# A change to a kernel

A Trainium2 kernel in raw Bass. Each change is traced through the code before it is run; then its result is given, and at the end why.

## The inputs

The reference program's inputs, by name, type and shape:

~~~text
x: float32 [8, 512, 256]
ctx_1024: float32 [8, 1024, 256]
mask_BxSxS2_bk0: bool [8, 512, 1024]
L0_xattn_w_q: float32 [256, 256]
L0_xattn_w_k: float32 [256, 256]
L0_xattn_w_v: float32 [256, 256]
L0_xattn_w_o: float32 [256, 256]
L0_ffn_w_router: float32 [256]
L0_ffn_W_qkv: float32 [768, 256]
L0_ffn_W_out: float32 [256, 256]
L0_ffn_g1: float32 [256]
L0_ffn_g2: float32 [256]
L0_ffn_W1: float32 [682, 256]
L0_ffn_W2: float32 [682, 256]
L0_ffn_W3: float32 [256, 682]
~~~

## The kernel

This version passes the check below. Parts that the changes do not touch are left out, as marked.

~~~python
from contextlib import ExitStack
import concourse.bass as bass
from concourse import mybir
P = 128
B = 8
S = 512
SK = 1024
D = 256
H = 16
HD = D // H
HV = HD + 1
KC = D // P
QT = S // P
KT = SK // P
WORDS = SK // 4
M2 = 2
H8 = H // M2
# ... lines 18 to 20 left out
N_PAIR = 3
CAP = 128
DFF = 682
FT = 6
# ... lines 25 to 28 left out
F32 = mybir.dt.float32
BF16 = mybir.dt.bfloat16
U8 = mybir.dt.uint8
I32 = mybir.dt.int32
ALU = mybir.AluOpType
ACT = mybir.ActivationFunctionType
# ... lines 35 to 41 stand in the diff
           ("P", "V0", 4, True), ("P", "K10", 5, False), ("F", "spread", 6, False), ("P", "K11:0", 7, False), ("P", "K11:1", 8, False),
           ("P", "xT0", 9, False), ("P", "xT1", 10, False), ("F", "gather", 11, False), ("P", "V1", 12, False),
           ("F", "hidT", 13, False), ("F", "kq", 14, False), ("F", "v", 15, False),
           ("F", "fs", FS_STEP, False), ("P", "Q0:0", 17, False), ("P", "Q0:1", 18, False), ("F", "pv", 19, False),
           ("P", "V2", 20, False), ("F", "wout", 21, False), ("P", "V3", 22, False), ("F", "hid2T", 23, False),
           ("F", "u0", 24, False), ("F", "w0", 25, False), ("F", "u1", 26, False), ("F", "w1", 27, False),
           ("F", "down:0", 28, False), ("F", "down:1", 29, False), ("P", "Q1:0", 30, False), ("P", "Q1:1", 31, False)]
ACT_SLOT = [("P", "K00", 0), ("P", "K01", 1), ("P", "K10", 5), ("F", "spread", 6), ("P", "K11", 8), ("P", "xT0", 9),
            ("P", "xT1", 10), ("F", "hidT", 13), ("F", "v", 15), ("F", "fs", FS_STEP), ("P", "differ", 21),
            ("F", "hid2T", 23), ("F", "u0", 24), ("F", "u1", 26)]
DVE_ORDER = [("A", "norm3"), ("F", "wo0"), ("F", "wo1"), ("P", "V0"), ("F", "y"), ("P", "stats"), ("P", "xn"), ("F", "rank0"),
             ("N", "norm0"), ("F", "rank1"), ("F", "rank2"), ("F", "rank3"), ("F", "gather"), ("P", "V1"), ("F", "base"),
             ("F", "kq"), ("N", "norm1"), ("P", "Q0"), ("F", "pv"), ("P", "V2"), ("F", "wout"), ("P", "V3"),
             ("N", "norm2"), ("F", "u0"), ("F", "w0"), ("F", "u1"), ("F", "w1"), ("F", "down"), ("P", "Q1")]
PE_SLOT_0 = [("I", "valid", 0, False), ("I", "V0", 0, False), ("I", "V1", 1, False), ("I", "K10", 2, False),
             ("I", "V2", 3, False), ("I", "K11", 4, False), ("I", "V3", 5, False), ("I", "Q1", 6, False), ("P", "K00", 8, False), ("P", "K01", 9, False),
             ("P", "K10", 10, False), ("P", "K11", 11, False), ("P", "V0", 12, False), ("P", "V1", 13, False),
             ("P", "xT0", 15, False), ("P", "xT1", 17, False), ("P", "V2", 18, False), ("P", "Q0", 19, False),
             ("P", "V3", 21, False), ("P", "Q1", 23, False)]
ACT_SLOT_0 = [("I", "K10", 2), ("I", "K11", 4), ("P", "K00", 8), ("P", "K01", 9), ("P", "K10", 10), ("P", "K11", 11),
              ("P", "xT0", 15), ("P", "xT1", 17), ("P", "differ", 20)]
# ... lines 63 to 75 stand in the diff
              "pv", "wout", "hid2T", "u0", "w0", "u1", "w1", "down"]
ACT_FFN_MAX = ["spread", "hidT", "v", "exp0", "exp1", "pT0", "pT1", "pT2", "pT3", "hid2T", "u0", "u1"]
DVE_FFN_MAX = ["wo0", "wo1", "y", "rank0", "rank1", "rank2", "rank3", "gather", "base", "kq", "sc0", "sc1", "soft0", "sc2", "sc3", "soft1",
               "pv", "wout", "u0", "w0", "u1", "w1", "down"]
POOL_FFN_MAX = ["var", "rms0", "rms1", "add"]
def program(nc, io, out):
    with ExitStack() as top:
        sb = lambda name, shape, dt=F32: top.enter_context(nc.sbuf_tensor(name, shape, dt))
        sem = lambda name: top.enter_context(nc.semaphore(name))
        pair_bank = [top.enter_context(nc.psum_tensor(f"pair_bank{i}", [P, 2, 512], F32)) for i in range(N_PAIR)]
        o_bank = top.enter_context(nc.psum_tensor("o_bank", [P, 512], F32))
        m_bank = top.enter_context(nc.psum_tensor("m_bank", [P, 512], F32))
        bank = [pair_bank[i // 2][:, i % 2] for i in range(2 * N_PAIR)] + [o_bank[:], m_bank[:]]
        ident = sb("ident", [P, P])
        ones_col = sb("ones_col", [P, 1])
        iota_r = sb("iota_r", [P, CAP])
        before = sb("before", [P, QT, S], BF16)
        block_of = sb("block_of", [P, H8])
        parity = sb("parity", [P, 2])
        causal = sb("causal", [P, CAP])
        neg_half = sb("neg_half", [P, QT])
        wq, wk, wv = (sb(n, [P, KC, D]) for n in ("wq_sb", "wk_sb", "wv_sb"))
        wo = sb("wo", [P, KC, D])
        wqkv = sb("wqkv", [P, KC, 3 * D])
        wout = sb("wout", [P, KC, D])
        w1, w2 = (sb(n, [P, KC, FT * P]) for n in ("w1", "w2"))
        w3 = sb("w3", [P, FT, D])
        wr_b, g1_b, g2_b = (sb(n, [P, D]) for n in ("wr_b", "g1_b", "g2_b"))
        valid = sb("valid", [P, B, KT])
        all_valid = sb("all_valid", [P, KT])
        ctx_in = sb("ctx_in", [P, KC, SK])
# ... lines 107 to 109 left out
        k_sb = [sb(f"k_sb{i}", [P, M2, SK]) for i in range(2)]
        q_sb = [sb(f"q_sb{i}", [P, M2, 2, S]) for i in range(2)]
# ... lines 112 to 120 left out
        o_t = sb("o_t", [P, KC, S])
        inv_all = sb("inv_all", [P, B * G, S // 32])
        x1 = sb("x1", [P, QT, D])
# ... lines 124 to 127 left out
        base = sb("base", [P, QT, D])
        stats2 = sb("stats2", [P, QT, 6])
        mv2 = sb("mv2", [P, QT, 2])
        veps2, rstd2 = sb("veps2", [P, QT]), sb("rstd2", [P, QT])
        score, rank = sb("score", [P, QT]), sb("rank", [P, QT, 2])
        all_scores = sb("all_scores", [P, S])
        ties = [sb(f"ties{i}", [P, S]) for i in range(2)]
# ... lines 135 to 140 left out
        hid_t = sb("hid_t", [P, KC, CAP])
        hid2_t = sb("hid2_t", [P, KC, CAP])
        k_f = sb("k_f", [P, M2, CAP])
        q_f = sb("q_f", [P, M2, 2, CAP])
# ... lines 145 to 166 left out
        bank_free = [sem(f"bank_free{i}") for i in range(8)]
        done = {n: sem(f"{n}_done") for n in (
            "K", "V", "xT", "Q", "wo", "spread", "gather", "hidT", "kq", "v", "sc", "pT", "pv", "wout", "hid2T", "u",
            "w", "down", "flag")}
        s_ready, s_free = [sem(f"s_ready{i}") for i in range(N_PAIR)], [sem(f"s_free{i}") for i in range(N_PAIR)]
        o_ready, o_free, o_t_ready = sem("o_ready"), sem("o_free"), sem("o_t_ready")
        xres_in, x1_free = sem("xres_in"), sem("x1_free")
        var2_ready, rstd2_ready = sem("var2_ready"), sem("rstd2_ready")
        score_ready, all_ready, sel_ready, added, add_done = (
            sem("score_ready"), sem("all_ready"), sem("sel_ready"), sem("added"), sem("add_done"))
        ms_ready, rms_ready, hid_ready, hidT_sb = sem("ms_ready"), sem("rms_ready"), sem("hid_ready"), sem("hidT_sb")
        v_s_ready, kq_sb, pf_ready, pf_causal = sem("v_s_ready"), sem("kq_sb"), sem("pf_ready"), sem("pf_causal")
# ... lines 179 to 181 left out
        base_ready, base_stored, checks_ready = sem("base_ready"), sem("base_stored"), sem("checks_ready")
# ... lines 183 to 191 left out
        def load_residual(sp, b):
            sp.wait_ge(x1_free, 1)
            sp.sem_inc(x1_free, -1)
            sp.dma_start(x1[:], io["x"][b].rearrange("(t p) d -> p t d", p=P)).then_inc(xres_in, 16)
# ... lines 196 to 199 left out
        def store(sp, b):
            sp.wait_ge(base_ready, 1)
            sp.sem_inc(base_ready, -1)
            sp.dma_start(out[b].rearrange("(t p) d -> p t d", p=P), base[:]).then_inc(base_stored, 16)
# ... lines 204 to 208 left out
        def product(dst, pairs, begins=True, ends=True):
            for n, (a, c) in enumerate(pairs):
                for j in strips:
                    last = nc.tensor.matmul(dst[j], a[:, j], c, start=(begins and n == 0),
                                            stop=(ends and n == len(pairs) - 1))
            return last
        def share(part, n):
            return range(n) if part is None else range(part * n // 2, (part + 1) * n // 2)
        def spare_products(n, dst):
            for k in range(n):
                last = nc.tensor.matmul(dst, before[:, 0, 0:P], before[:, 1], start=True, stop=True)
            return last
        def take_bank(pe, i):
            pe.wait_ge(bank_free[i], 1)
            pe.sem_inc(bank_free[i], -1)
            return bank[i]
        def pe_project(pe, stage, i, part=None):
            if stage[0] == "K":
# ... lines 227 to 230 left out
                dst = bank[i] if part == 1 else take_bank(pe, i)
                last = product(dst, [(wk[:, c, m * P:(m + 1) * P], ctx_in[:, c, half * 512:(half + 1) * 512])
                                     for c in share(part, KC)], part != 1, part != 0)
                if part != 0:
                    last.then_inc(done["K"], 1)
            elif stage[0] == "V":
                n = int(stage[1])
                dst = take_bank(pe, i)
                for e in range(2):
                    t = 2 * n + e
                    last = product(dst[:, e * D:(e + 1) * D],
                                   [(ctx_in[:, c, t * P:(t + 1) * P], wv[:, c, :]) for c in range(KC)])
                last.then_inc(done["V"], 1)
            elif stage[0:2] == "xT":
# ... lines 245 to 248 left out
                dst = take_bank(pe, i)
                transposes(dst, [xn[:, t, c * P:(c + 1) * P] for t in range(QT)]).then_inc(done["xT"], 1)
            elif stage[0] == "Q":
                m = int(stage[1])
                if m == 0 and part != 1:
                    pe.wait_ge(xT_sb, 2)
                    pe.sem_inc(xT_sb, -2)
                dst = bank[i] if part == 1 else take_bank(pe, i)
                last = product(dst, [(wq[:, c, m * P:(m + 1) * P], xn_t[:, c]) for c in share(part, KC)], part != 1, part != 0)
# ... lines 258 to 264 stand in the diff
                    pe.sem_inc(o_t_ready, -2)
                dst = take_bank(pe, i)
                for e in range(2):
                    t = 2 * pr + e
                    last = product(dst[:, e * D:(e + 1) * D], [(o_t[:, m, t * P:(t + 1) * P], wo[:, m]) for m in range(M2)])
                last.then_inc(done["wo"], 1)
            elif stage == "spread":
                pe.wait_ge(score_ready, 1)
                pe.sem_inc(score_ready, -1)
                dst = take_bank(pe, i)
                transposes(dst, [score[:, t:t + 1].broadcast_to([P, P]) for t in range(QT)]).then_inc(done["spread"], 1)
            elif stage == "gather":
                pe.wait_ge(sel_ready, 1)
                pe.sem_inc(sel_ready, -1)
                dst = take_bank(pe, i)
                product(dst[:, 0:D + 1], [(sel[:, t], y_tok[:, t]) for t in range(QT)]).then_inc(done["gather"], 1)
            elif stage == "hidT":
                pe.wait_ge(hid_ready, 1)
# ... lines 283 to 288 stand in the diff
                dst = take_bank(pe, i)
                for n, first in enumerate((D, D + P, 0, P)):
                    last = product(dst[:, n * CAP:(n + 1) * CAP],
                                   [(wqkv[:, c, first:first + P], hid_t[:, c]) for c in range(KC)])
                last.then_inc(done["kq"], 1)
            elif stage == "v":
                dst = take_bank(pe, i)
                product(dst[:, 0:D], [(hid_t[:, c], wqkv[:, c, 2 * D:3 * D]) for c in range(KC)]).then_inc(done["v"], 1)
            elif stage == "pv":
# ... lines 298 to 301 left out
                dst = take_bank(pe, i)
                for g in range(G):
                    m, par = g // 2, g % 2
                    for r in range(HG):
                        h = H8 * m + 2 * r + par
                        last = nc.tensor.matmul(dst[32 * r:32 * r + 32, g * CAP:(g + 1) * CAP], v_s[:, HV * h:HV * h + 32], p_head(h),
                                                start=True, stop=True)
                last.then_inc(done["pv"], 1)
            elif stage == "wout":
                pe.wait_ge(os_ready, 1)
                pe.sem_inc(os_ready, -1)
                dst = take_bank(pe, i)
                product(dst[:, 0:D], [(os_t[:, m], wout[:, m]) for m in range(M2)]).then_inc(done["wout"], 1)
            elif stage == "hid2T":
                pe.wait_ge(hid2_ready, 1)
                pe.sem_inc(hid2_ready, -1)
                dst = take_bank(pe, i)
                transposes(dst, [x_res[:, c * P:(c + 1) * P] for c in range(KC)]).then_inc(done["hid2T"], 1)
            elif stage in ("u0", "u1", "w0", "w1"):
                r = int(stage[1])
                if stage == "u0":
                    pe.wait_ge(hid2T_sb, 1)
                    pe.sem_inc(hid2T_sb, -1)
                w = w1 if stage[0] == "u" else w2
                dst = take_bank(pe, i)
                for f in range(3):
                    last = product(dst[:, f * P:(f + 1) * P],
                                   [(w[:, c, (3 * r + f) * P:(3 * r + f + 1) * P], hid2_t[:, c]) for c in range(KC)])
# ... lines 330 to 337 left out
            elif stage == "flag":
# ... lines 339 to 341 left out
                nc.tensor.matmul(bank[i][0:1, 0:3], ones_col[:], checks[:], start=True, stop=True).then_inc(done["flag"], 1)
# ... lines 343 to 345 left out
        def query_tile(b, s, r):
            m, par = s // KT // 2, s // KT % 2
            return q_sb[b % 2][32 * r:32 * r + 32, m, par, :]
        def ring(b, s, e, after=0):
            n = STEPS * b + s + max(b - 1, 0) + (b > 0 and s > FS_STEP) + after
            return (2 * n + e) % N_PAIR
        def pe_ffn_scores(pe, b, s):
            pe.wait_ge(kq_sb, 1)
            pe.sem_inc(kq_sb, -1)
# ... lines 355 to 404 left out
        def act_project(act, stage, b, i):
            if stage[0] == "K":
# ... lines 407 to 409 left out
                nc.scalar.activation(k_sb[b % 2][:, m, half * 512:(half + 1) * 512], bank[i], ACT.Copy
                                     ).then_inc(bank_free[i], 1)
                act.drain().then_inc(k_sb_ready, 1)
            elif stage[0:2] == "xT":
# ... lines 414 to 416 left out
                nc.scalar.activation(xn_t[:, c], bank[i], ACT.Copy).then_inc(bank_free[i], 1)
# ... lines 418 to 423 left out
        def act_ffn(act, stage, i):
            if stage == "spread":
                act.wait_ge(done["spread"], 1)
                act.sem_inc(done["spread"], -1)
                nc.scalar.activation(all_scores[:], bank[i], ACT.Copy).then_inc(bank_free[i], 1)
                act.drain().then_inc(all_ready, 1)
            elif stage == "hidT":
                act.wait_ge(done["hidT"], 1)
                act.sem_inc(done["hidT"], -1)
                nc.scalar.activation(hid_t[:], bank[i][:, 0:D].rearrange("p (c k) -> p c k", c=KC), ACT.Copy
                                     ).then_inc(bank_free[i], 1)
                act.drain().then_inc(hidT_sb, 1)
            elif stage == "v":
                act.wait_ge(done["v"], 1)
                act.sem_inc(done["v"], -1)
                nc.scalar.activation(by_head(v_s[:])[:, :, 0:HD], bank[i][:, 0:D].rearrange("p (h d) -> p h d", h=H), ACT.Copy
                                     ).then_inc(bank_free[i], 1)
                act.drain().then_inc(v_s_ready, 1)
            elif stage == "hid2T":
                act.wait_ge(done["hid2T"], 1)
                act.sem_inc(done["hid2T"], -1)
                nc.scalar.activation(hid2_t[:], bank[i][:, 0:D].rearrange("p (c k) -> p c k", c=KC), ACT.Copy
                                     ).then_inc(bank_free[i], 1)
                act.drain().then_inc(hid2T_sb, 1)
            elif stage in ("u0", "u1"):
# ... lines 449 to 453 left out
                nc.scalar.activation(half_tanh[r][:], bank[i][:, 0:3 * P], ACT.Tanh, scale=0.5).then_inc(tanh_ready, 1)
# ... lines 455 to 463 left out
        def dve_norm(dve, b, g):
            m, par = g // 2, g % 2
            dve.wait_ge(o_ready, 1)
            dve.sem_inc(o_ready, -1)
            nc.vector.transpose(o_blk[:], o_bank[:]).then_inc(o_free, 1)
# ... lines 469 to 474 left out
            if par == 1:
                dve.drain()
                nc.vector.transpose(o_t[:, m], o_nrm[:]).then_inc(o_t_ready, 1)
        def dve_project(dve, stage, b, i, ok, general=False):
            if stage == "stats":
# ... lines 480 to 484 left out
                for t in range(QT):
                    nc.vector.bn_aggr(mv[:, t], stats[:, t])
                dve.drain().then_inc(var_ready, 1)
            elif stage == "xn":
                dve.wait_ge(rstd_ready, 1)
                dve.sem_inc(rstd_ready, -1)
                if general:
                    nc.vector.tensor_tensor(rstd[:], rstd[:], has_key[:], ALU.mult)
                    dve.drain()
                for t in range(QT):
                    nc.vector.tensor_scalar(xn[:, t], x_in[:, t], mv[:, t, 0:1], rstd[:, t:t + 1],
                                            ALU.subtract, ALU.mult)
                dve.drain().then_inc(xn_ready, 1)
                dve.drain().then_inc(x_free, 1)
            elif stage[0] == "V":
# ... lines 500 to 505 left out
                for e in range(2):
                    t = 2 * n + e
                    last = nc.vector.tensor_scalar(by_head(va[b % 2][:, t])[:, :, 0:HD],
                                                   bank[i][:, e * D:(e + 1) * D].rearrange("p (h d) -> p h d", h=H),
                                                   ok[:, t:t + 1], None, ALU.mult)
                last.then_inc(bank_free[i], 1)
# ... lines 512 to 514 left out
            elif stage[0] == "Q":
# ... lines 516 to 518 left out
                for par in range(2):
                    last = nc.vector.tensor_scalar(q_sb[b % 2][:, m, par], bank[i], parity[:, par:par + 1], None, ALU.mult)
                last.then_inc(bank_free[i], 1)
                dve.drain().then_inc(q_sb_ready, 1)
        def square_sum(dve, src, col):
            nc.vector.scalar_tensor_tensor(out=squares[:], in0=src, scalar=1.0, in1=src, op0=ALU.mult, op1=ALU.mult,
                                           accum_out=ms[:, col:col + 1])
            dve.drain().then_inc(ms_ready, 1)
# ... lines 527 to 533 stand in the diff
                    dve.sem_inc(xres_in, -16)
                dve.wait_ge(done["wo"], 1)
                dve.sem_inc(done["wo"], -1)
                nc.vector.tensor_tensor(x1[:, 2 * pr:2 * pr + 2], x1[:, 2 * pr:2 * pr + 2],
                                        bank[i].rearrange("p (t d) -> p t d", t=2), ALU.add).then_inc(bank_free[i], 1)
                dve.drain()
                for t in (2 * pr, 2 * pr + 1):
                    nc.vector.bn_stats(stats2[:, t], x1[:, t])
                if pr == 1:
                    dve.drain()
                    for t in range(QT):
                        nc.vector.bn_aggr(mv2[:, t], stats2[:, t])
                    dve.drain().then_inc(var2_ready, 1)
            elif stage == "y":
                dve.wait_ge(rstd2_ready, 1)
                dve.sem_inc(rstd2_ready, -1)
                for t in range(QT):
                    nc.vector.tensor_scalar(y[:, t], x1[:, t], mv2[:, t, 0:1], rstd2[:, t:t + 1], ALU.subtract, ALU.mult)
                dve.drain()
                for t in range(QT):
                    unused = ties[t // 2][:, (t % 2) * D:(t % 2 + 1) * D]
                    nc.vector.scalar_tensor_tensor(out=unused, in0=y[:, t], scalar=1.0, in1=wr_b[:], op0=ALU.mult,
                                                   op1=ALU.mult, accum_out=score[:, t:t + 1])
# ... lines 557 to 570 stand in the diff
                    select(t - 1)
                if t == QT - 1:
# ... lines 573 to 578 stand in the diff
                nc.vector.tensor_copy(x_sel[:], bank[i][:, 0:D])
                dve.drain()
                square_sum(dve, x_sel[:], 0)
                dve.wait_ge(add_done, 1)
                dve.sem_inc(add_done, -1)
                nc.vector.tensor_scalar(row_of[:], bank[i][:, D:D + 1], float(S - 1), first_row[:], ALU.min, ALU.add
                                        ).then_inc(bank_free[i], 1)
                dve.drain()
                nc.vector.tensor_scalar(first_row[:], first_row[:], float(S), None, ALU.add)
                dve.wait_ge(rms_ready, 1)
                dve.sem_inc(rms_ready, -1)
                nc.vector.scalar_tensor_tensor(out=hid[:], in0=x_sel[:], scalar=ms[:, 0:1], in1=g1_b[:],
                                               op0=ALU.mult, op1=ALU.mult).then_inc(hid_ready, 1)
            elif stage == "base":
# ... lines 593 to 598 stand in the diff
                nc.vector.tensor_copy(k_f[:], bank[i][:, 0:D].rearrange("p (m k) -> p m k", m=M2))
                for par in range(2):
                    last = nc.vector.tensor_scalar(q_f[:, :, par], bank[i][:, D:2 * D].rearrange("p (m k) -> p m k", m=M2),
                                                   parity[:, par:par + 1], None, ALU.mult)
                last.then_inc(bank_free[i], 1)
                dve.drain().then_inc(kq_sb, 1)
            elif stage == "pv":
                dve.wait_ge(done["pv"], 1)
                dve.sem_inc(done["pv"], -1)
                nc.vector.transpose(o_blk[:], bank[i]).then_inc(bank_free[i], 1)
# ... lines 609 to 611 left out
                sums = o_blk[:].rearrange("p (m a c r) -> p m a c r", m=M2, a=2, r=32)
                inv = inv_f[:, b].rearrange("p (m a c) -> p m a c", m=M2, a=2)
                for par in range(2):
                    nc.vector.tensor_tensor(f_nrm[:, :, :, par * HD:(par + 1) * HD], sums[:, :, par, :, 0:HD],
                                            inv[:, :, par].unsqueeze(3).broadcast_to([P, M2, QT, HD]), ALU.mult)
# ... lines 617 to 619 left out
            elif stage == "wout":
                dve.wait_ge(done["wout"], 1)
                dve.sem_inc(done["wout"], -1)
                nc.vector.tensor_tensor(x_res[:], x_sel[:], bank[i][:, 0:D], ALU.add)
                dve.drain()
                square_sum(dve, x_res[:], 2)
                nc.vector.tensor_copy(att[:], bank[i][:, 0:D]).then_inc(bank_free[i], 1)
                dve.wait_ge(rms_ready, 1)
                dve.sem_inc(rms_ready, -1)
                nc.vector.scalar_tensor_tensor(out=x_res[:], in0=x_res[:], scalar=ms[:, 2:3], in1=g2_b[:],
                                               op0=ALU.mult, op1=ALU.mult).then_inc(hid2_ready, 1)
            elif stage in ("u0", "u1"):
# ... lines 632 to 634 left out
                nc.vector.scalar_tensor_tensor(out=silu2[r][:], in0=half_tanh[r][:], scalar=1.0, in1=bank[i][:, 0:3 * P],
                                               op0=ALU.add, op1=ALU.mult).then_inc(bank_free[i], 1)
                dve.drain().then_inc(tanh_free, 1)
            elif stage in ("w0", "w1"):
# ... lines 639 to 641 left out
                nc.vector.scalar_tensor_tensor(out=gate[:, 3 * r:3 * r + 3].rearrange("p f k -> p (f k)"), in0=bank[i][:, 0:3 * P],
                                               scalar=0.5, in1=silu2[r][:], op0=ALU.mult, op1=ALU.mult
                                               ).then_inc(bank_free[i], 1)
                dve.drain().then_inc(gate_ready, 1)
            elif stage == "check":
                nc.vector.tensor_scalar(ties[0][:, 0:B * S // 32], inv_f[:].rearrange("p b c -> p (b c)"), DEN_LOW, None,
                                        ALU.is_ge)
                dve.drain()
                nc.vector.scalar_tensor_tensor(out=ties[0][:, 0:B * S // 32], in0=inv_f[:].rearrange("p b c -> p (b c)"),
                                               scalar=DEN_HIGH, in1=ties[0][:, 0:B * S // 32], op0=ALU.is_le, op1=ALU.mult,
                                               accum_out=checks[:, 2:3])
                dve.drain().then_inc(checks_ready, 1)
            elif stage == "down":
                dve.wait_ge(done["down"], 1)
                dve.sem_inc(done["down"], -1)
                nc.vector.tensor_tensor(att[:], att[:], bank[i][:, 0:D], ALU.add).then_inc(bank_free[i], 1)
                dve.drain().then_inc(delta_ready, 1)
        def pool_project(pool, stage):
            if stage == "var":
                pool.wait_ge(var_ready, 1)
                pool.sem_inc(var_ready, -1)
                nc.gpsimd.tensor_scalar(veps[:], mv[:, :, 1], LN_EPS, None, ALU.add)
                pool.drain()
                nc.gpsimd.tensor_tensor(rstd[:], veps[:], neg_half[:], ALU.pow).then_inc(rstd_ready, 1)
            elif stage == "differ":
                pool.wait_ge(mask_ready, 32)
                pool.sem_inc(mask_ready, -32)
                first = mask_row[:].bitcast(I32)
                for t in range(QT):
                    last = nc.gpsimd.tensor_tensor(mask_words[:, t * WORDS:(t + 1) * WORDS], mask_words[:, t * WORDS:(t + 1) * WORDS],
                                                   first, ALU.subtract)
                last.then_inc(differ_ready, 1)
        def pool_ffn(pool, stage, n=None):
            if stage == "var":
                pool.wait_ge(var2_ready, 1)
                pool.sem_inc(var2_ready, -1)
                nc.gpsimd.tensor_scalar(veps2[:], mv2[:, :, 1], LN_EPS, None, ALU.add)
                pool.drain()
                nc.gpsimd.tensor_tensor(rstd2[:], veps2[:], neg_half[:], ALU.pow).then_inc(rstd2_ready, 1)
            elif stage == "causal":
                for e in range(2):
                    pool.wait_ge(pf_ready, 1)
                    pool.sem_inc(pf_ready, -1)
                    half = p_f[:, 2 * e:2 * e + 2].rearrange("p r m a k -> p (r m a) k")
                    last = nc.gpsimd.affine_select(out=half, in_=half, compare_op=ALU.is_ge, fill=0.0, base=0,
# ... lines 687 to 700 stand in the diff
                pool.sem_inc(ms_ready, -1)
                nc.gpsimd.tensor_scalar(ms[:, col + 1:col + 2], ms[:, col:col + 1], 1.0 / D, RMS_EPS, ALU.mult, ALU.add)
                pool.drain()
                nc.gpsimd.tensor_tensor(ms[:, col:col + 1], ms[:, col + 1:col + 2], neg_half[:, 0:1], ALU.pow
                                        ).then_inc(rms_ready, 1)
# ... lines 706 to 708 left out
        with ExitStack() as ctx:
# ... lines 710 to 716 left out
            def _(sp):
# ... lines 718 to 734 left out
                sp.dma_start(wo[:], io["woT"].rearrange("(c p) n -> p c n", p=P)).then_inc(w_in["ffn_w"], 16)
                sp.dma_start(wqkv[:], io["wqkvT"].rearrange("(c p) n -> p c n", p=P)).then_inc(w_in["ffn_w"], 16)
                sp.dma_start(wout[:], io["woutT"].rearrange("(c p) n -> p c n", p=P)).then_inc(w_in["ffn_w"], 16)
                sp.dma_start(w1[:, :, 0:DFF], io["w1T"].rearrange("(c p) n -> p c n", p=P)).then_inc(w_in["ffn_w"], 16)
# ... lines 739 to 743 left out
                for dst, name in ((wr_b, "w_router"), (g1_b, "g1"), (g2_b, "g2")):
                    sp.dma_start(dst[:], io[name].partition_broadcast(P)).then_inc(w_in["ffn_w"], 16)
                for b in range(B):
                    if b + 2 < B:
                        load_x(sp, b + 2)
                    if b > 0:
                        load_residual(sp, b)
                        store(sp, b - 1)
                    if b + 1 < B:
                        load_mask_and_row(b + 1)
# ... lines 754 to 760 stand in the diff
                nc.gpsimd.memset(before[:], 1.0).then_inc(before_set, 1)
                nc.gpsimd.memset(ident[:], 0.0)
                nc.gpsimd.memset(neg_half[:], -0.5)
                nc.gpsimd.memset(causal[:], 0.0)
                nc.gpsimd.memset(block_of[:], 1.0)
# ... lines 766 to 769 left out
                nc.gpsimd.affine_select(out=ident[:], in_=ident[:], compare_op=ALU.not_equal, fill=1.0, base=0,
                                        pattern=[[-1, P]], channel_multiplier=1)
                nc.gpsimd.affine_select(out=block_of[:], in_=block_of[:], compare_op=ALU.is_ge, fill=0.0,
                                        base=0, pattern=[[-HD, H8]], channel_multiplier=1)
                pool.drain()
                nc.gpsimd.affine_select(out=block_of[:], in_=block_of[:], compare_op=ALU.is_gt, fill=0.0,
                                        base=HD, pattern=[[HD, H8]], channel_multiplier=-1)
                pool.drain().then_inc(consts, 1)
                pool_project(pool, "var")
                nc.gpsimd.memset(w1[:, :, DFF:], 0.0)
# ... lines 780 to 784 left out
                nc.gpsimd.iota(y_tok[:, :, D], pattern=[[P, QT]], base=0, channel_multiplier=1,
                               allow_small_or_imprecise_dtypes=True)
                nc.gpsimd.iota(iota_r[:], pattern=[[1, CAP]], base=0, channel_multiplier=0,
                               allow_small_or_imprecise_dtypes=True)
                pool.wait_ge(spare_done, 1)
                for t in range(QT):
                    nc.gpsimd.affine_select(out=before[:, t], in_=before[:, t], compare_op=ALU.is_gt, fill=0.0,
                                            base=t * P, pattern=[[-1, S]], channel_multiplier=1)
                nc.gpsimd.affine_select(out=causal[:], in_=causal[:], compare_op=ALU.is_ge, fill=-1e30,
                                        base=0, pattern=[[-1, CAP]], channel_multiplier=1)
# ... lines 795 to 805 left out
            def _(act):
# ... lines 807 to 825 left out
                act_project(act, "differ", B - 1, MISC)
                for stage in ACT_FFN:
                    if stage == "fs":
                        act_ffn_scores(act, B - 1, STEPS - 1)
                    else:
                        act_ffn(act, stage, BANK_LAST[stage])
            @block.vector
            def _(dve):
                for s in bank_free:
# ... lines 835 to 840 left out
                dve.sem_inc(add_done, 1)
                nc.vector.memset(first_row[:], 0.0)
                dve_project(dve, "stats", 0, MISC, None)
                dve.wait_ge(consts, 1)
                nc.vector.tensor_reduce(parity[:], block_of[:].rearrange("p (h a) -> p a h", a=2), op=ALU.add, axis=AX.X)
                dve_project(dve, "xn", 0, MISC, None)
                dve_project(dve, "Q0", 0, BANK_FIRST["Q0"], None)
                dve.wait_ge(w_in["rows"], 16 * B)
                nc.vector.tensor_scalar(rows[:], rows_u8[:], -1.0, 1.0, ALU.mult, ALU.add).then_inc(valid_ready, 1)
                dve.wait_ge(valid_t, 1)
                nc.vector.tensor_copy(valid[:].rearrange("p b t -> p (b t)"), bank[BANK_FIRST["valid"]][:, 0:B * KT]
                                      ).then_inc(bank_free[BANK_FIRST["valid"]], 1)
                dve.drain()
                for b in range(B):
# ... lines 855 to 857 left out
                    for stage, kind in slots(b, DVE_ORDER if b > 0 else DVE_ORDER_0):
# ... lines 859 to 862 left out
                            dve_norm(dve, b, int(stage[4]))
                        elif kind in ("P", "I"):
                            dve_project(dve, stage, b + (kind == "P"), MISC, valid[:, b + (kind == "P")])
                        else:
                            dve_ffn(dve, stage, b - 1, MISC)
# ... lines 868 to 874 stand in the diff
                dve.drain()
                nc.vector.scalar_tensor_tensor(out=ties[0][:], in0=inv_all[:].rearrange("p n c -> p (n c)"), scalar=DEN_HIGH,
                                               in1=ties[0][:], op0=ALU.is_le, op1=ALU.mult, accum_out=checks[:, 0:1])
# ... lines 878 to 884 stand in the diff
                dve.sem_inc(done["flag"], -1)
                nc.vector.tensor_scalar(flags[0:1, 0:1], bank[BANK_LAST["flag"]][0:1, 0:1], float(P * B * G * S // 32), None,
                                        ALU.not_equal)
                nc.vector.tensor_scalar(flags[0:1, 1:2], bank[BANK_LAST["flag"]][0:1, 1:2], 0.0, None, ALU.is_gt)
                nc.vector.tensor_scalar(flags[0:1, 2:3], bank[BANK_LAST["flag"]][0:1, 2:3], float(P * B * S // 32), None,
# ... lines 890 to 894 left out
            def _(pe):
                def stage_part(name):
                    return name.split(":")[0], MISC, int(name.split(":")[1]) if ":" in name else None
                def valid_keys():
# ... lines 899 to 901 left out
                    dst = take_bank(pe, BANK_FIRST["valid"])
                    nc.tensor.transpose(dst[:, 0:B * KT], rows[:], ident[0:B * KT, 0:B * KT]).then_inc(valid_t, 1)
                pe.wait_ge(before_set, 1)
                spare_products(SPARE_FIRST, o_bank[:])
# ... lines 906 to 913 left out
                spare_products(SPARE_Q0, o_bank[:]).then_inc(spare_done, 1)
                for i in range(2 * N_PAIR):
                    pe.wait_ge(bank_free[i], 1)
                for b in range(B):
# ... lines 918 to 920 left out
                    for s in range(STEPS):
# ... lines 922 to 931 left out
                        for stage, at, early, kind in todo:
# ... lines 933 to 936 left out
                            elif at == s and not early and stage == "fs":
                                pe_ffn_scores(pe, b, s)
                            elif at == s and not early:
                                pe_ffn(pe, *stage_part(stage))
                pe_values(pe, B - 1, STEPS - 1)
                for p in range(N_PAIR):
                    pe.wait_ge(s_free[p], 1)
                for stage in PE_FFN:
# ... lines 945 to 951 stand in the diff
                        name, _, part = stage_part(stage)
                        pe_ffn(pe, name, BANK_LAST[name], part)
        with ExitStack() as ctx:
            own = lambda name, shape, dt=F32: ctx.enter_context(nc.sbuf_tensor(name, shape, dt))
            mask_bf = k_sb[1][:].rearrange("p m k -> p (m k)").bitcast(BF16).rearrange("p (t k) -> p t k", t=QT)
# ... lines 957 to 964 left out
            k_block = probs[1][:].rearrange("p r q -> p (r q)").rearrange("p (m h k) -> p m h k", m=M2, h=H8)
            sc = va[1][:].rearrange("p t n -> p (t n)")[:, 0:H * CAP].rearrange("p (h k) -> p h k", h=H)
# ... lines 967 to 974 left out
            def pe_ffn_max(pe, stage, i):
                n = int(stage[2])
                if stage == "sc0":
                    pe.wait_ge(kq_sb, 1)
                    pe.sem_inc(kq_sb, -1)
# ... lines 980 to 982 left out
                dst = take_bank(pe, i)
                if stage[0:2] == "sc":
                    m, e = n // 2, n % 2
                    nc.tensor.matmul(dst, q_f[:, m, 0], k_block[:, m, 4 * e:4 * e + 4, :], start=True, stop=True
# ... lines 987 to 989 left out
            def act_ffn_max(act, stage, i):
# ... lines 991 to 996 left out
                else:
# ... lines 998 to 1000 left out
                    nc.scalar.activation(p_f[:, 2 * (n % 2):2 * (n % 2) + 2, n // 2],
                                         bank[i].rearrange("p (r a k) -> p r a k", r=2, a=2), ACT.Copy
                                         ).then_inc(bank_free[i], 1)
# ... lines 1004 to 1006 left out
            def dve_ffn_max(dve, stage, i):
                if stage == "kq":
                    dve.wait_ge(done["kq"], 1)
                    dve.sem_inc(done["kq"], -1)
                    for m in range(M2):
                        nc.vector.tensor_tensor(
                            k_block[:, m], bank[i][:, m * CAP:(m + 1) * CAP].unsqueeze(1).broadcast_to([P, H8, CAP]),
                            block_of[:].unsqueeze(2).broadcast_to([P, H8, CAP]), ALU.mult)
                    nc.vector.tensor_copy(q_f[:, :, 0], bank[i][:, D:2 * D].rearrange("p (m k) -> p m k", m=M2)
                                          ).then_inc(bank_free[i], 1)
                    dve.drain().then_inc(kq_sb, 1)
                elif stage[0:2] == "sc":
# ... lines 1019 to 1021 left out
                    nc.vector.tensor_tensor(sc[:, 4 * n:4 * n + 4], bank[i].rearrange("p (h k) -> p h k", h=4),
                                            causal[:].unsqueeze(1).broadcast_to([P, 4, CAP]), ALU.add
                                            ).then_inc(bank_free[i], 1)
                else:
                    m = int(stage[4])
                    half = slice(H8 * m, H8 * m + H8)
                    nc.vector.tensor_reduce(s_max[:, half], sc[:, half], op=ALU.max, axis=AX.X)
                    dve.drain()
                    nc.vector.tensor_tensor(sc[:, half], sc[:, half],
                                            s_max[:, half].unsqueeze(2).broadcast_to([P, H8, CAP]),
                                            ALU.subtract).then_inc(scm_ready, 1)
# ... lines 1033 to 1038 stand in the diff
                        load_ctx(sp, b)
                        load_mask(sp, b)
                        load_residual(sp, b)
                        store(sp, b)
                    sp.wait_ge(added, 32 * B)
            @block.gpsimd
# ... lines 1045 to 1050 stand in the diff
                            pool_ffn(pool, stage, B + b)
            @block.scalar
            def _(act):
                general = act.value_load(flags_i[0:1, 0:1], min_val=0, max_val=1)
                with act.If(general == 1):
                    with act.Fori(0, B) as b:
                        for stage in ("K00", "K01", "K10", "K11", "xT0", "xT1"):
                            act_project(act, stage, 0, MISC)
# ... lines 1059 to 1064 left out
                        for stage in ACT_FFN_MAX:
                            if stage[0:2] in ("ex", "pT"):
                                act_ffn_max(act, stage, MISC)
                            else:
                                act_ffn(act, stage, MISC)
            @block.vector
            def _(dve):
                general = dve.value_load(flags_i[0:1, 0:1], min_val=0, max_val=1)
                with dve.If(general == 1):
                    nc.vector.tensor_scalar(lower[:], ident[:], -BIG, None, ALU.mult)
# ... lines 1075 to 1080 left out
                    with dve.Fori(0, B) as b:
                        dve_project(dve, "stats", 0, MISC, None)
# ... lines 1083 to 1086 left out
                        nc.vector.tensor_reduce(masked[:], mask_bf, op=ALU.add, axis=AX.X)
# ... lines 1088 to 1090 left out
                        for t in range(QT):
                            nc.vector.tensor_scalar(mask_fix[:, t], mask_bf[:, t], has_key[:, t:t + 1], None, ALU.mult)
# ... lines 1093 to 1106 left out
                        nc.vector.tensor_copy(neg_rows[0:H, :], bank[MISC][0:H, :]).then_inc(bank_free[MISC], 1)
# ... lines 1108 to 1219 left out
~~~

## The check

Each version is built for the chip and then run in the instruction-level simulator with its race detector on. The run must end, and the outputs must be finite and agree with the reference within bounds. A version can fail by a data race, a semaphore race, a deadlock, NaN or inf, wrong values, a read of memory that it has not written, or a refusal by the build. The simulator fills memory that was never written with NaN and refuses most reads of bytes that still belong to an earlier tile. The race detector takes semaphore waits and drains, with what follows from them, as order. Queue order serves between TensorE's matmuls and transposes, except in the row-tile case below; on another engine it does not order a compute instruction's write after an earlier compute instruction's read, whatever the distance. It also counts as data races, when nothing orders them, two engines on one PSUM bank and 32-partition quadrant, reads included; two matmuls from different row tiles of one tiling mode into one bank and quadrant; and two Pool instructions in which different Q7 cores both read or both write the same 16 partitions, the cores being counted from each operand's start partition. A wait on an engine's compute instruction covers its earlier compute instructions. Most reads of SBUF or PSUM bytes last written under another tensor's name are refused, padding included.

## Change 1, to the kernel above

~~~diff
--- before.py
+++ after.py
@@ -35,7 +35,7 @@
 AX = mybir.AxisListType
 MISC = 7
 BANK_FIRST = {"xT0": 0, "xT1": 1, "K00": 2, "Q0": 3, "K01": 4, "valid": MISC}
-BANK_LAST = {"wo0": 0, "wo1": 1, "spread": 7, "gather": 0, "hidT": 7, "kq": 0, "v": 1, "pv": 7, "wout": 0,
+BANK_LAST = {"wo": 0, "spread": 4, "rank0": 4, "rank1": 4, "rank2": 4, "rank3": 4, "gather": 0, "hidT": 7, "k,q": 0, "v": 7, "pv": 7, "wout": 0,
              "hid2T": 1, "flag": 6, "u0": 7, "w0": 0, "u1": 1, "w1": 2, "down": 3}
 FS_STEP = 16
 PE_SLOT = [("P", "K00", 0, False), ("P", "K01", 1, False), ("F", "wo0", 2, False), ("F", "wo1", 3, False),
@@ -63,13 +63,13 @@
 DVE_ORDER_0 = [("I", "V0"), ("I", "V1"), ("I", "V2"), ("I", "V3"), ("I", "Q1"), ("P", "stats"), ("N", "norm0"), ("P", "xn"), ("P", "V0"),
                ("P", "V1"), ("N", "norm1"), ("P", "V2"), ("P", "Q0"), ("P", "V3"), ("P", "Q1"), ("N", "norm2")]
 POOL_ORDER = [("F", "var"), ("P", "var"), ("F", "rms0"), ("F", "causal"), ("F", "rms1"), ("P", "differ"), ("F", "add")]
-PE_FFN = ["wo0", "wo1", "spread", "gather", "hidT", "kq", "v", "fs", "pv", "wout", "hid2T", "flag", "u0", "w0", "u1",
+PE_FFN = ["wo", "spread", "gather", "hidT", "k,q", "v", "fs", "pv", "wout", "hid2T", "flag", "u0", "u1", "w0",
           "w1", "down:0", "down:1"]
-ACT_FFN = ["spread", "hidT", "v", "fs", "hid2T", "u0", "u1"]
-DVE_FFN = ["wo0", "wo1", "y", "rank0", "rank1", "rank2", "rank3", "gather", "base", "kq", "pv", "wout", "check", "u0", "w0", "u1", "w1",
+ACT_FFN = ["hidT", "v", "fs", "hid2T", "u0", "u1"]
+DVE_FFN = ["wo", "score", "rank0", "rank1", "rank2", "rank3", "gather", "base", "k,q", "pv", "wout", "check", "u0", "u1", "w0", "w1",
            "down"]
 POOL_FFN = ["var", "rms0", "causal", "rms1", "add"]
-SPARE = {"wo0": 12, "spread": 24, "gather": 36, "hidT": 10, "pv": 14, "wout": 6, "hid2T": 10}
+SPARE = {"wo": 2, "spread": 17, "gather": 27, "hidT": 10, "pv": 14, "wout": 6, "hid2T": 10}
 SPARE_FIRST = 18
 SPARE_Q0 = 10
 PE_FFN_MAX = ["wo0", "wo1", "spread", "gather", "hidT", "kq", "v", "sc0", "sc1", "sc2", "sc3", "pT0", "pT1", "pT2", "pT3",
@@ -258,7 +258,16 @@
                 if part != 0:
                     last.then_inc(done["Q"], 1)
         def pe_ffn(pe, stage, i, part=None):
-            if stage in ("wo0", "wo1"):
+            if stage == "wo":
+                pe.wait_ge(o_t_ready, 1)
+                tiles = [take_bank(pe, i + t)[:, 0:D] for t in range(QT)]
+                for t in range(QT):
+                    product(tiles[t], [(o_t[:, 0, t * P:(t + 1) * P], wo[:, 0])], ends=False)
+                pe.wait_ge(o_t_ready, 2)
+                pe.sem_inc(o_t_ready, -2)
+                for t in range(QT):
+                    product(tiles[t], [(o_t[:, 1, t * P:(t + 1) * P], wo[:, 1])], begins=False).then_inc(done["wo"], 1)
+            elif stage in ("wo0", "wo1"):
                 pr = int(stage[2])
                 if pr == 0:
                     pe.wait_ge(o_t_ready, 2)
@@ -283,6 +292,16 @@
                 pe.sem_inc(hid_ready, -1)
                 dst = take_bank(pe, i)
                 transposes(dst, [hid[:, c * P:(c + 1) * P] for c in range(KC)]).then_inc(done["hidT"], 1)
+            elif stage == "k,q":
+                pe.wait_ge(hidT_sb, 1)
+                pe.sem_inc(hidT_sb, -1)
+                for e in range(2):
+                    dst = take_bank(pe, i + e)
+                    for n in range(2):
+                        first = (D if e == 0 else 0) + n * P
+                        last = product(dst[:, n * CAP:(n + 1) * CAP],
+                                       [(wqkv[:, c, first:first + P], hid_t[:, c]) for c in range(KC)])
+                    last.then_inc(done["kq"], 1)
             elif stage == "kq":
                 pe.wait_ge(hidT_sb, 1)
                 pe.sem_inc(hidT_sb, -1)
@@ -527,7 +546,33 @@
         def select(t):
             nc.vector.tensor_scalar(sel[:, t], iota_r[:], rank[:, t, 0:1], rank[:, t, 1:2], ALU.subtract, ALU.is_equal)
         def dve_ffn(dve, stage, b, i):
-            if stage in ("wo0", "wo1"):
+            if stage == "wo":
+                dve.wait_ge(xres_in, 16)
+                dve.sem_inc(xres_in, -16)
+                for t in range(QT):
+                    dve.wait_ge(done["wo"], 1)
+                    dve.sem_inc(done["wo"], -1)
+                    nc.vector.tensor_tensor(x1[:, t], x1[:, t], bank[i + t][:, 0:D], ALU.add).then_inc(bank_free[i + t], 1)
+                    dve.drain()
+                    nc.vector.bn_stats(stats2[:, t], x1[:, t])
+                dve.drain()
+                for t in range(QT):
+                    nc.vector.bn_aggr(mv2[:, t], stats2[:, t])
+                dve.drain().then_inc(var2_ready, 1)
+            elif stage == "score":
+                for t in range(QT):
+                    nc.vector.tensor_scalar(y[:, t], x1[:, t], mv2[:, t, 0:1], None, ALU.subtract)
+                dve.wait_ge(rstd2_ready, 1)
+                dve.sem_inc(rstd2_ready, -1)
+                dve.drain()
+                for t in range(QT):
+                    unused = ties[t // 2][:, (t % 2) * D:(t % 2 + 1) * D]
+                    nc.vector.scalar_tensor_tensor(out=unused, in0=y[:, t], scalar=rstd2[:, t:t + 1], in1=wr_b[:], op0=ALU.mult,
+                                                   op1=ALU.mult, accum_out=score[:, t:t + 1])
+                dve.drain().then_inc(score_ready, 1)
+                for t in range(QT):
+                    nc.vector.tensor_scalar(y[:, t], y[:, t], rstd2[:, t:t + 1], None, ALU.mult)
+            elif stage in ("wo0", "wo1"):
                 pr = int(stage[2])
                 if pr == 0:
                     dve.wait_ge(xres_in, 16)
@@ -557,14 +602,18 @@
                 dve.drain().then_inc(score_ready, 1)
             elif stage in ("rank0", "rank1", "rank2", "rank3"):
                 t = int(stage[4])
-                if t == 0:
+                others = all_scores[:] if i == MISC else bank[i]
+                if t == 0 and i == MISC:
                     dve.wait_ge(all_ready, 1)
                     dve.sem_inc(all_ready, -1)
+                elif t == 0:
+                    dve.wait_ge(done["spread"], 1)
+                    dve.sem_inc(done["spread"], -1)
                 ahead, behind = slice(0, (t + 1) * P), slice(t * P, S)
-                nc.vector.scalar_tensor_tensor(out=ties[0][:, ahead], in0=all_scores[:, ahead], scalar=score[:, t:t + 1],
+                nc.vector.scalar_tensor_tensor(out=ties[0][:, ahead], in0=others[:, ahead], scalar=score[:, t:t + 1],
                                                in1=before[:, t, ahead], op0=ALU.is_ge, op1=ALU.mult,
                                                accum_out=rank[:, t, 0:1])
-                nc.vector.scalar_tensor_tensor(out=ties[1][:, behind], in0=all_scores[:, behind], scalar=score[:, t:t + 1],
+                nc.vector.scalar_tensor_tensor(out=ties[1][:, behind], in0=others[:, behind], scalar=score[:, t:t + 1],
                                                in1=before[:, t, behind], op0=ALU.is_gt, op1=ALU.is_gt,
                                                accum_out=rank[:, t, 1:2])
                 if t > 0:
@@ -573,6 +622,8 @@
                     dve.drain()
                     select(t)
                     dve.drain().then_inc(sel_ready, 1)
+                    if i != MISC:
+                        dve.sem_inc(bank_free[i], 1)
             elif stage == "gather":
                 dve.wait_ge(done["gather"], 1)
                 dve.sem_inc(done["gather"], -1)
@@ -593,6 +644,17 @@
                 nc.vector.tensor_tensor(base[:], x1[:], y, ALU.add)
                 dve.drain().then_inc(x1_free, 1)
                 dve.drain().then_inc(base_ready, 1)
+            elif stage == "k,q":
+                dve.wait_ge(done["kq"], 1)
+                dve.sem_inc(done["kq"], -1)
+                nc.vector.tensor_copy(k_f[:], bank[i][:, 0:D].rearrange("p (m k) -> p m k", m=M2)).then_inc(bank_free[i], 1)
+                dve.wait_ge(done["kq"], 1)
+                dve.sem_inc(done["kq"], -1)
+                for par in range(2):
+                    last = nc.vector.tensor_scalar(q_f[:, :, par], bank[i + 1][:, 0:D].rearrange("p (m k) -> p m k", m=M2),
+                                                   parity[:, par:par + 1], None, ALU.mult)
+                last.then_inc(bank_free[i + 1], 1)
+                dve.drain().then_inc(kq_sb, 1)
             elif stage == "kq":
                 dve.wait_ge(done["kq"], 1)
                 dve.sem_inc(done["kq"], -1)
@@ -687,14 +749,15 @@
                                                    pattern=[[0, H8], [1, CAP]], channel_multiplier=-1)
                 last.then_inc(pf_causal, 1)
             elif stage == "add":
+                pool.wait_ge(base_stored, 16)
+                pool.sem_inc(base_stored, -16)
                 pool.wait_ge(delta_ready, 1)
                 pool.sem_inc(delta_ready, -1)
-                pool.wait_ge(base_stored, 16)
-                pool.sem_inc(base_stored, -16)
                 nc.gpsimd.indirect_dma_start(out.rearrange("b s d -> (b s) d"), bass.IndirectOffsetOnAxis(row_of[:, 0:1], 0),
                                              att[:], None, compute_op=ALU.add).then_inc(added, 16)
-                pool.wait_ge(added, 16 * (n + 1))
-                pool.sem_inc(add_done, 1)
+                if n != B - 1:
+                    pool.wait_ge(added, 16 * (n + 1))
+                    pool.sem_inc(add_done, 1)
             elif stage in ("rms0", "rms1"):
                 col = 2 * int(stage[3])
                 pool.wait_ge(ms_ready, 1)
@@ -754,7 +817,6 @@
                     if b + 2 < B:
                         load_ctx(sp, b + 2)
                 store(sp, B - 1)
-                sp.wait_ge(added, 16 * B)
             N_FFN_W = 10
             @block.gpsimd
             def _(pool):
@@ -868,7 +930,7 @@
                 dve.drain()
                 dve_norm(dve, B - 1, G - 1)
                 dve.drain()
-                for stage in ("wo0", "wo1", "y"):
+                for stage in DVE_FFN[:2]:
                     dve_ffn(dve, stage, B - 1, BANK_LAST.get(stage, MISC))
                     dve.drain()
                 nc.vector.tensor_scalar(ties[0][:], inv_all[:].rearrange("p n c -> p (n c)"), DEN_LOW, None, ALU.is_ge)
@@ -878,7 +940,7 @@
                 dve.wait_ge(mask_free, 1)
                 nc.vector.tensor_reduce(checks[:, 1:2], differs[:], op=ALU.add, axis=AX.X)
                 dve.drain()
-                for stage in DVE_FFN[3:]:
+                for stage in DVE_FFN[2:]:
                     dve_ffn(dve, stage, B - 1, BANK_LAST.get(stage, MISC))
                     dve.drain()
                 dve.wait_ge(done["flag"], 1)
@@ -945,7 +1007,7 @@
                     if stage == "spread":
                         pe.wait_ge(o_free, 1)
                     if stage in SPARE:
-                        spare_products(SPARE[stage], bank[1] if stage == "wo0" else o_bank[:])
+                        spare_products(SPARE[stage], bank[4] if stage == "wo" else o_bank[:])
                     if stage == "fs":
                         pe_ffn_scores(pe, B - 1, STEPS - 1)
                     else:
@@ -1033,6 +1095,7 @@
             @block.sync
             def _(sp):
                 general = sp.value_load(flags_i[0:1, 0:1], min_val=0, max_val=1)
+                sp.wait_ge(added, 16 * B)
                 with sp.If(general == 1):
                     with sp.Fori(0, B) as b:
                         load_x(sp, b)
@@ -1045,6 +1108,8 @@
             def _(pool):
                 general = pool.value_load(flags_i[0:1, 0:1], min_val=0, max_val=1)
                 with pool.If(general == 1):
+                    pool.wait_ge(added, 16 * B)
+                    pool.sem_inc(add_done, 1)
                     for b in range(B):
                         pool_project(pool, "var")
                         for stage in POOL_FFN_MAX:
~~~

### Trace

1. The hunks in order.
 - BANK_LAST: tail `wo` takes banks 0..3, `spread` and the ranks use 4, `k,q` takes 0 and 1, and `v` moves to 7.
 - PE_FFN, ACT_FFN, DVE_FFN, SPARE: new tail stage names, ACT loses `spread`, u1 goes ahead of w0, and the filler counts change.
 - pe_ffn: new `wo` (o_t_ready, done["wo"] four times) and new `k,q` (done["kq"] twice).
 - dve_ffn: new `wo` and `score`. The ranks read `bank[4]` instead of all_scores when `i != MISC`, and rank3 frees the bank. New `k,q`.
 - pool `add`: two waits swapped, and the final wait and add_done increment skipped for n = B-1.
 - SP: the wait on `added` moves to the second block. The tail slices become `[:2]` and `[2:]`. The filler before `wo` writes bank 4. Pool in the general branch waits for `added` and increments add_done.

2. Names and slices. Old `[3:]` began at rank0. The new list is wo, score, rank0, ..., so `[2:]` also begins at rank0. `BANK_LAST[name]` is needed for every PE stage except fs: wo, spread, gather, hidT, "k,q", v, pv, wout, hid2T, flag, u0, u1, w0, w1 and down are all present. "k,q" holds no colon, so stage_part leaves it whole. `score`, `check` and `base` get MISC through `.get`, and the printed `score` code does not use i. Batches 0..6 keep wo0/wo1/y/kq with MISC.

3. Filler on bank 4. Is anyone still reading it? Pair 2 holds banks 4 and 5, and the last softmax reads may be there. `for p in range(N_PAIR): pe.wait_ge(s_free[p], 1)` precedes the PE_FFN loop and covers all three pairs, so banks 2, 3 and 4 are as quiet as bank 1 was. The later spread transposes follow the filler in TensorE order.

4. PE `wo`. bank_free[0..3] stand at 1: the startup loop `pe.wait_ge(bank_free[i], 1)` does not decrement, and printed main-loop stages use MISC. The four takes bring them to 0. The m = 0 products use start=True, stop=False. Then comes `wait_ge(o_t_ready, 2)`, a decrement by 2, and the m = 1 products with start=False. Could one group's start clear another's bits? The Trainium skill's PSUM page limits the clearing to one bank and the written quadrants, and each t has its own bank, so the partial sums survive.

5. Can `wait_ge(o_t_ready, 1)` be met by the wrong increment? Batch 6's wo0 waited for 2 and subtracted 2. Batch 7 then gets its first increment from norm1 (m = 0) and its second from norm3 (m = 1), both on DVE, with `dve.drain()` before the transpose in between. Value 1 or 2 both imply that o_t[:, 0] is written. DVE may write o_t[:, 1] meanwhile, and PE reads that only after 2.

6. DVE `wo`. For t = 0: wait done["wo"], subtract 1, read bank 0, free it, drain, bn_stats. For t = 3: the same with bank 3. PE writes bank t+1 while DVE reads bank t, which are different banks. The four increments come from PE in order, and the k-th wait/decrement needs k of them. A drain stands before bn_aggr and another before var2_ready. The xres_in 16 is taken once, as wo0 took it.

7. `score`. y = x1 - mean is written before rstd2 is awaited. Who read y last? The batch 6 gather matmul, whose done["gather"] DVE consumed, and batch 6 DVE work behind drains. Then comes the wait for rstd2_ready, a drain, and the accumulating multiply with scalar rstd2, then wr_b: (x - mean)*rstd rounded in fp32, times wr, so the scores equal the old ones. Does the in-place scaling of y race with the earlier reads? `dve.drain().then_inc(score_ready, 1)` stands between. Does PE read unscaled y? Spread reads score only; gather waits for sel_ready, which follows several drains.

8. Ranks from bank 4. The operand is one PSUM fp32 tensor with `before` in SBUF, legal for DVE. Spread fills all 512 columns by four transposes. rank0 waits done["spread"] and subtracts 1. Could it meet batch 6's increment? ACT subtracted that before its drain incremented all_ready, which DVE waited on in batch 6, so it is gone. ACT no longer waits on done["spread"] in the tail, so no one starves; all_ready is neither raised nor awaited there. PE's 27 fillers during the ranks go to o_bank, after the o_free wait. rank3 drains and then restores bank_free[4] to 1.

9. fs. It uses score pairs, and its exact lines are left out. Could it overwrite a bank still being read? Banks 2 and 3 were read before score_ready, bank 4 before sel_ready, and banks 0 and 1 (gather, k, q) before kq_sb. PE passes all of these before fs, so any pair is safe against the new DVE reads. v now sits in bank 7, outside the pairs.

10. `k,q`. Bank 0 receives columns D and D+P (k), bank 1 receives 0 and P (q), the same order as (D, D+P, 0, P). Bank 0 was freed by gather's row_of instruction, bank 1 by wo t = 1. The two groups in a bank are complete and lie on disjoint columns, so the second start harms nothing. DVE copies k from `bank[i][:, 0:D]` and q from bank 1, then drains into kq_sb once; pe_ffn_scores takes 1.

11. Later banks. Bank 7: hidT, v, pv, u0. hidT and v are freed by ACT and pv by DVE before each next take. Bank 1: q, hid2T (ACT frees), u1. Bank 0: k, wout, w0. Bank 2 is w1 and bank 3 is down, both free at 1 since wo.

12. Order u0, u1, w0, w1. Is there a cycle? PE runs u0 and u1, ACT makes both tanh, and DVE u1 needs ACT u1, which needs PE u1, now issued earlier. w0 needs bank 0, freed by DVE's att copy in wout. half_tanh[r] and silu2[r] are indexed by r, so u1 does not overwrite what w0 reads. The tanh_free wait is left out, but DVE u0 still precedes u1. down comes after both gates.

13. `add`. Neither delta_ready nor base_stored depends on the other being consumed first: SP's store needs only base_ready. Both are still awaited before the accumulate DMA, so the plain store has landed. Gathers: the initial 1 serves gather 0, and add k serves gather k+1 up to gather 7. The skipped increment of add 7 had no main-path consumer.

14. Completion. After Pool issues the last `add`, one DMA may be in flight reading att and row_of. Every path of SP then executes `sp.wait_ge(added, 16 * B)` = 128 outside the If, so the run cannot end with the add pending, and general stores follow it. In the general branch Pool waits for 128 and raises add_done to 1 for the first gather; iterations use n = 8..15, so `n != B - 1` holds. Could a general add raise `added` before SP's wait? It needs base_stored from SP's later store, so no. row_of is rewritten only after add_done, and att later still. Whether att and row_of are top-level tensors is left out; the shared functions using them are defined at top level.

15. Weighing. No count, bank or buffer fails in the printed lines. The riskiest new access is the ranks' direct read of bank 4, a score-pair bank, closed by `s_free` before it and by the drain into sel_ready that PE awaits before gather and fs. The last add is covered by SP's unconditional wait. The left-out lines leave a small residue. The forecast is that the version passes.

Verdict before the run: it passes the check (chance of passing: 88 in 100).

### Result

The version passed the check. It also gave the right result on a Trainium2 chip.

## Why change 1 passed

A near version failed with a data race:

~~~text
PsumBankConflict: PSUM bank conflict (core 0): PE WRITE(pair_bank1) and the earlier Activation READ(pair_bank1) both use PSUM bank 2, partitions 0-31, and nothing orders them: the earlier instruction is Activation instruction #630 and engine PE is only synchronized with Activation instructions through #629.
Prior Instruction I-2578 : ACT Activation out=[dt.float32@v_s_set:[[288, 128], [17, 16], [1, 16]]] in=[dt.float32@pair_bank1_set:[[1024, 128], [1, 256]], 0, 1, 0] func=ActivationFunctionType.Copy  update:S[bank_free2]++1
[cut]
~~~

From that version to this one:

~~~diff
--- before.py
+++ after.py
@@ -36,5 +36,5 @@
 MISC = 7
 BANK_FIRST = {"xT0": 0, "xT1": 1, "K00": 2, "Q0": 3, "K01": 4, "valid": MISC}
-BANK_LAST = {"wo": 0, "spread": 4, "rank0": 4, "rank1": 4, "rank2": 4, "rank3": 4, "gather": 0, "hidT": 7, "k,q": 0, "v": 2, "pv": 7, "wout": 0,
+BANK_LAST = {"wo": 0, "spread": 4, "rank0": 4, "rank1": 4, "rank2": 4, "rank3": 4, "gather": 0, "hidT": 7, "k,q": 0, "v": 7, "pv": 7, "wout": 0,
              "hid2T": 1, "flag": 6, "u0": 7, "w0": 0, "u1": 1, "w1": 2, "down": 3}
 FS_STEP = 16
~~~

The weak point is the bank that `v` uses just before `fs`. `fs` writes two of the three score pairs, and banks 0 to 5 hold the three. The tail waits on `s_free` before the PE_FFN loop, and a later `bank_free` increment is not part of that wait.

In the near version `"v": 2` made ACT copy `v_s` out of bank 2. The message names that copy, `out=[dt.float32@v_s_set...`, whose only update is `S[bank_free2]++1`. A PE write to pair_bank1 followed while PE was synchronized with ACT only through #629, one short of the read, #630. The writer is likely a score matmul of `fs`; the cut message does not print it.

Here `"v": 7` puts the copy in `m_bank`, outside every pair. The next user of bank 7 in PE_FFN is `pv`, whose `take_bank` runs `pe.wait_ge(bank_free[i], 1)`, which the ACT copy raises. The deciding rule, that two engines on one bank and quadrant need an order, comes from the message and the Trainium skill's PSUM page, which describes `PSUM_COLLISION` for such overlap. The other pair banks read in the tail before `fs` (0 to 4) are read by DVE ahead of `score_ready`, `sel_ready` or `kq_sb`, which PE awaits.

The trace in hindsight. The forecast was right. Step 9 decided it: it asked whether `fs` could overwrite a bank still being read, closed banks 0 to 4 by semaphores, and noted "v now sits in bank 7, outside the pairs". Step 11 closed bank 7's reuse. Step 15 ranked the bank 4 rank reads as riskiest, while the near run failed on the `v` bank. Steps 9, 12 and 14 leaned on left-out lines: the `fs` body, the `tanh_free` wait, and where `att` and `row_of` are allocated. The pass settles these for the checker, and the chip gave the right result.

To carry over. When a stage's bank assignment changes, check that semaphore waits or drains, with what follows from them, order the next writer of that bank after its reader. Here score writes into pair banks were not ordered by `bank_free`, so the ACT-read `v` just before `fs` had to stay outside the pairs that `fs` writes.
